# A change to a kernel

A Trainium2 kernel in raw Bass. Each change is traced through the code before it is run; then its result is given, and at the end why.

## The inputs

From the reference program:

~~~python
kernel_name = 'mk_seq_preln_d1_jaxref_r2_7b48f2'
_drawn_inputs = setup_inputs
def setup_inputs(seed: int=0):
    np.random.seed(seed)
    _w = jnp.asarray
    def _L0_attn_setup():
        import jax, jax.numpy as jnp
        import numpy as np
        D_MODEL = 512
        D_STATE = 128
        key = jax.random.key(seed)
        ks = jax.random.split(key, 16)
        dm, ds = (D_MODEL, D_STATE)
        def lin(kw, kb, out_f, in_f):
            bound = 1.0 / np.sqrt(in_f)
            W = jax.random.uniform(kw, (out_f, in_f), jnp.float32, -bound, bound)
            b = jax.random.uniform(kb, (out_f,), jnp.float32, -bound, bound)
            return (W, b)
        x = jax.random.normal(ks[0], (8, 1024, dm), jnp.float32)
        A = jax.random.normal(ks[1], (ds, ds), jnp.float32) * 0.05
        B_w, B_b = lin(ks[2], ks[3], ds, dm)
        C_w, C_b = lin(ks[4], ks[5], dm, ds)
        D_w, D_b = lin(ks[6], ks[7], dm, dm)
        s_w1, s_b1 = lin(ks[8], ks[9], dm // 2, dm)
        s_w2, s_b2 = lin(ks[10], ks[11], ds, dm // 2)
        g_w, g_b = lin(ks[12], ks[13], dm, dm)
        return {'x': x, 'A': A, 'B_w': B_w, 'B_b': B_b, 'C_w': C_w, 'C_b': C_b, 'D_w': D_w, 'D_b': D_b, 's_w1': s_w1, 's_b1': s_b1, 's_w2': s_w2, 's_b2': s_b2, 'g_w': g_w, 'g_b': g_b}
    _L0_attn_in = _L0_attn_setup()
    def _L0_ffn_setup():
        import jax, jax.numpy as jnp
        import numpy as np
        B, S, H, E = (2, 4096, 512, 8)
        SCALE = 0.5
        key = jax.random.key(seed)
        k1, k2 = jax.random.split(key)
        x = jax.random.normal(k1, (B, S, H), dtype=jnp.float32)
        gate_w = jax.random.normal(k2, (E, H), dtype=jnp.float32) * 0.02
        coeff = SCALE * (1.0 + 0.05 * jnp.arange(E, dtype=jnp.float32))
        expert_w = coeff[:, None, None] * jnp.eye(H, dtype=jnp.float32)
        return {'x': x, 'gate_w': gate_w, 'expert_w': expert_w}
    _L0_ffn_in = _L0_ffn_setup()
    _d = {'L0_attn_x': _L0_attn_in['x'], 'L0_attn_A': _L0_attn_in['A'], 'L0_attn_B_w': _L0_attn_in['B_w'], 'L0_attn_B_b': _L0_attn_in['B_b'], 'L0_attn_C_w': _L0_attn_in['C_w'], 'L0_attn_C_b': _L0_attn_in['C_b'], 'L0_attn_D_w': _L0_attn_in['D_w'], 'L0_attn_D_b': _L0_attn_in['D_b'], 'L0_attn_s_w1': _L0_attn_in['s_w1'], 'L0_attn_s_b1': _L0_attn_in['s_b1'], 'L0_attn_s_w2': _L0_attn_in['s_w2'], 'L0_attn_s_b2': _L0_attn_in['s_b2'], 'L0_attn_g_w': _L0_attn_in['g_w'], 'L0_attn_g_b': _L0_attn_in['g_b'], 'L0_ffn_gate_w': _L0_ffn_in['gate_w'], 'L0_ffn_expert_w': _L0_ffn_in['expert_w']}
    _x0 = _d['L0_attn_x']
    _d['L0_attn_x'] = jax.random.normal(jax.random.fold_in(jax.random.key(seed), 1), (2, 4096, 512), dtype=_x0.dtype)
    del _x0
    return _d
def setup_inputs(seed=0):
    import zlib
    import numpy as np
    out = dict(_drawn_inputs(seed))
    spreads = {}
    factors = {'L0_attn_B_b': 8.0,
     'L0_attn_D_b': 4.368,
     'L0_attn_s_w1': 6.165,
     'L0_attn_s_b1': 46.174,
     'L0_attn_s_w2': 6.0,
     'L0_attn_s_b2': 64.0,
     'L0_attn_g_b': 8.0}
    for name, (base, spread) in spreads.items():
        noise = np.random.default_rng([zlib.crc32(name.encode()), seed]).standard_normal(out[name].shape)
        drawn = base * np.exp(spread * noise) if base else spread * noise
        out[name] = jnp.asarray(drawn.astype(out[name].dtype))
    for name, factor in factors.items():
        out[name] = (out[name] * factor).astype(out[name].dtype)
    return out
~~~

## The kernel

This version passes the check below. Parts that the changes do not touch are left out, as marked.

~~~python
import concourse.bass as bass
from concourse import mybir
from contextlib import ExitStack
def preln_ssm_moe_kernel(nc, x, A, B_w, B_b, C_w, C_b, D_w, D_b, s_w1, s_b1, s_w2, s_b2, g_w, g_b,
                         gate_w, expert_w, out):
    f32, f32r, bf16, i32 = mybir.dt.float32, mybir.dt.float32r, mybir.dt.bfloat16, mybir.dt.int32
    ALU, ACT, AX = mybir.AluOpType, mybir.ActivationFunctionType, mybir.AxisListType
    P = 128
    NB, S, D = x.shape
    NS = A.shape[0]
    DH = s_w1.shape[0]
    E = expert_w.shape[0]
    KD, KH = D // P, DH // P
    EPS = 1e-5
    TB = 512
    SB = TB // NB
    NT = TB // P
    NBLK = NB * S // TB
    LASTB = NBLK - 1
    J = 4
    CH = SB // J
    CW = CH * NB
    EC = (CH + 1) * NB
    KIN = J.bit_length() - 1
    LEVELS = [2 ** i for i in range(CH.bit_length())]
    NSTEP = 1 + KIN + len(LEVELS)
    POWERS = list(range(1, J + 1)) + [J * o for o in LEVELS[1:]]
    RW = D + 4
    MEAN, RSTD, TID = D, D + 1, D + 2
    REG = NB * S + P
    DUMMY = E * REG
    SLOTS = NB * S // P + E - 1
    OOB = NB * S
    RING = 3
    M = 4
    FULL = SLOTS // M
    SC_RANK, SC_COUNT, SC_TURN = 2 * NT * E, 4 * NT * E, 2 * P
    x_t = [x[n].rearrange("(b t p) d -> b p t d", t=SB // P, p=P) for n in range(NB)]
    out_rows = out.rearrange("n s d -> (n s) d")
    routed = nc.dram_tensor("routed_rows", (DUMMY + P, RW), f32, kind="Internal").ap()
    def wait(eng, sem, value):
        if not isinstance(value, int) or value > 0:
            eng.wait_ge(sem, value)
    with ExitStack() as keep:
        def psum(name):
            return keep.enter_context(nc.psum_tensor(name, [P, 512], f32))
        def sem(name):
            return keep.enter_context(nc.semaphore(name))
        def kb(name, shape, dt=f32):
            return keep.enter_context(nc.sbuf_tensor(name, shape, dt))
        Y = [psum(f"y{i}") for i in range(NT)]
        G, TP, SA, SC = psum("gates"), psum("turned"), psum("scan"), psum("scores")
        XT_BANKS = [SA, TP, SC, G]
# ... lines 54 to 89 left out
        with ExitStack() as main:
            def sb(name, shape, dt=f32):
                return main.enter_context(nc.sbuf_tensor(name, shape, dt))
            def pair(name, shape):
                return sb(name + "_hi", shape, f32r), sb(name + "_lo", shape, f32r)
            DwT, GwT = pair("DwT", [P, KD, D]), pair("GwT", [P, KD, D])
            s1T, s2T = pair("s1T", [P, KD, DH]), pair("s2T", [P, KH, NS])
            BwT, CwT = pair("BwT", [P, KD, NS]), pair("CwT", [P, D])
            AT = pair("A_powers", [P, len(POWERS), NS])
            bias_y, bias_g = sb("y_bias", [P, D]), sb("g_bias", [P, D])
            gbias = [sb(f"gated_bias{q}", [P, D]) for q in range(2)]
            b1, b2, bB = sb("s_b1_col", [P, KH]), sb("s_b2_col", [P, 1]), sb("B_b_col", [P, 1])
            xin, xn = sb("x_in", [P, NT, D]), sb("x_norm", [P, NT, D])
            xT = pair("xT", [P, KD, TB])
            silu = sb("silu", [P, KH, TB])
            sT = pair("siluT", [P, KH, TB])
            sel = sb("select", [P, TB])
# ... lines 107 to 109 left out
        with ExitStack() as later:
            We = [later.enter_context(nc.sbuf_tensor("expert" + h, [P, E, KD, D], f32r)) for h in ("_hi", "_lo")]
        z2 = z[:].rearrange("p j c n -> p (j c n)")
        powT, powP = xn2[:].rearrange("p t d -> p (t d)"), gate[:].rearrange("p t d -> p (t d)")
        bias_c = gbias[0]
        raw_C, raw_A, raw_gate = silu[:, 0, :], silu[:, 1, 0:NS], z2[0:E, :]
        S_ = {}
        for name in ("bias_loaded cols_loaded aux_loaded xin_loaded consts_made consts2_made pad_made ident_made "
                     "bias_sum w_turned w_hi w_lo pow_psum pow_copied pow_hi pow_lo "
                     "stats1 mv1_ready ve1_ready rstd1_ready xn_ready xT_psum xT_hi xT_lo "
                     "s1_psum s1_sig silu_ready silu_hi silu_lo bt_psum s2_psum sel_ready "
                     "scan_psum scan_sum scan_hi scan_lo down_psum h_sum h_hi h_lo carry_ready "
# ... lines 122 to 133 left out
        def counted_waits(eng, *waits):
            waits = [(sem, v if isinstance(v, int) else eng.to_reg(v)) for sem, v in waits]
            eng.wait_ge(S_["ident_made"], 1)
            for sem, v in waits:
                wait(eng, sem, v)
        def by_block(bank):
            return bank[:].rearrange("p (k t) -> p k t", k=KD)
        def token_order(t):
            return t[:].rearrange("p (n c j) -> p j c n", n=NB, j=J)
        JOBS = []
        for k in range(KD):
            JOBS.append((0, [(raw[:, 0, f, k * P:(k + 1) * P], f * P, P) for f in range(KH)], DH,
                         [h[:, k, :] for h in s1T]))
        JOBS.append((0, [(raw[:, 0, 2, k * P:(k + 1) * P], k * NS, P) for k in range(KD)], KD * NS,
                     [h[:].rearrange("p k n -> p (k n)") for h in BwT]))
# ... lines 149 to 157 left out
        RAW_NEED = [48, 16, 16]
        PREP_BANKS = Y + [G, TP, SA]
        def job_view(j):
            _, _, n, dst = JOBS[j]
            bank = PREP_BANKS[j % len(PREP_BANKS)][:, 0:n]
            return bank.rearrange("p (k e) -> p k e", e=E) if len(dst[0].shape) == 3 else bank
        PK = [1] + [2 ** i for i in range(1, POWERS[-1].bit_length() - 1)]
        def tslot(k):
            i = POWERS.index(k)
            return powT[:, i * NS:(i + 1) * NS]
        def pslot(k):
            i = PK.index(k)
            return raw_A if k == 1 else powP[:, i * NS:(i + 1) * NS]
        ROUNDS = [[("T", 1, 0, 0)], [("T", 2, 1, 1), ("P", 2, 1, 1)],
# ... lines 172 to 174 left out
        PREP = []
        for n in range(max(len(JOBS), len(ROUNDS))):
            PREP += [("job", n)] * (n < len(JOBS)) + [("pow", n)] * (n < len(ROUNDS))
        EBANKS = [G] + Y
        NE = E * KD
        NEB = len(EBANKS)
        E_STEPS = [5, 8, 10, 15]
        def by_pool(n):
            return n < KD or n % 3 == 0
        def pool_count(n):
            return sum(map(by_pool, range(n)))
        def dve_count(n):
            return n - pool_count(n)
        def turn_bank(b, i):
            return SA if isinstance(b, int) and b == LASTB and i % 2 else TP
        block = keep.enter_context(nc.Block())
        @block.sync
        def _(sp):
            def load_x(b):
                wait(sp, S_["xn_ready"], NT * b)
                for n in range(NB):
                    sp.dma_start(xin[:, 2 * n:2 * n + 2, :], x_t[n][b] if isinstance(b, int)
                                 else x_t[n][bass.ds(b, 1)].rearrange("o p t d -> p (o t) d")
                                 ).then_inc(S_["xin_loaded"], 16)
            def load_residual(b, q, turn):
                wait(sp, rows_sent[q], 16 * NT * turn)
                for n in range(NB):
                    sp.dma_start(xrow[q][:, 2 * n:2 * n + 2, 0:D], x_t[n][b] if isinstance(b, int)
                                 else x_t[n][bass.ds(b, 1)].rearrange("o p t d -> p (o t) d")
                                 ).then_inc(xres_loaded[q], 16)
            def load_expert(e):
                sp.dma_start(raw[:, e % RING], expert_w[e].rearrange("(f p) d -> p f d", p=P)
                             ).then_inc(raw_loaded[e % RING], 16)
# ... lines 208 to 229 left out
            load_residual(LASTB, 1, NBLK // 2 - 1)
            def load_experts(first, end):
                for e in range(first, end):
                    sp.wait_ge(S_["expert_turned"], KD * (e - RING + 1))
                    load_expert(e)
            load_experts(RING, RING + E_STEPS[3] // KD)
            sp.wait_ge(S_["ends_ready"], 1)
            for e in range(E):
                end = sp.value_load(end_rows[0:1, e:e + 1], min_val=0, max_val=DUMMY - P)
                sp.dma_start(routed[bass.ds(end, P), :], padrow[:]).then_inc(S_["pad_sent"], 16)
            load_experts(RING + E_STEPS[3] // KD, E)
            for q in range(2):
# ... lines 242 to 244 left out
            def load_slot(s, m):
                row = sp.value_load(slot_row[0:1, bass.ds(s, 1)], min_val=0, max_val=DUMMY)
                wait(sp, S_["slot_result"], s - M + 1)
                wait(sp, S_["slot_ids"], s - M + 1)
                sp.dma_start(rows[m], routed[bass.ds(row, P), :]).then_inc(row_loaded[m], 16)
# ... lines 250 to 257 left out
        def _(pool):
# ... lines 259 to 280 left out
            def rstd1(b):
                counted_waits(pool, (S_["mv1_ready"], b + 1))
                nc.gpsimd.tensor_scalar(ve1[:], mv1[:, :, 1], EPS, None, ALU.add).then_inc(S_["ve1_ready"], 1)
                pool.wait_ge(S_["ve1_ready"], b + 1)
                wait(pool, S_["xn_ready"], NT * b)
                nc.gpsimd.tensor_tensor(rs1[:], ve1[:], mhalf[:], ALU.pow).then_inc(S_["rstd1_ready"], 1)
            def residual(b, q):
                for i in range(NT):
                    pool.wait_ge(S_["biased"], NT * b + i + 1)
                    pool.wait_ge(S_["yg_ready"], NT * b + i + 1)
                    nc.gpsimd.tensor_tensor(xrow[q][:, i, 0:D], xrow[q][:, i, 0:D], gate[:, i, :],
                                            ALU.add).then_inc(S_["x1_ready"], 1)
            def rstd2(b, q):
                row_i = xrow[q][:].bitcast(i32)[:, :, TID]
                counted_waits(pool, (S_["mv2_ready"], b + 1))
                nc.gpsimd.tensor_scalar(ve2[:], mv2[:, :, 1], EPS, None, ALU.add).then_inc(S_["ve2_ready"], 1)
                nc.gpsimd.tensor_copy(xrow[q][:, :, MEAN], mv2[:, :, 0]).then_inc(S_["mean_copied"], 1)
                pool.wait_ge(S_["ve2_ready"], b + 1)
                nc.gpsimd.tensor_tensor(xrow[q][:, :, RSTD], ve2[:], mhalf[:], ALU.pow).then_inc(S_["rstd2_ready"], 1)
                counted_waits(pool, (S_["ids_ready"], b + 2))
                nc.gpsimd.tensor_scalar(row_i, row_i, float(2 * SB), None, ALU.add).then_inc(S_["ids_ready"], 1)
            def scatter(b, q):
                counted_waits(pool, (S_["dest_ready"], b + 1), (S_["rstd2_ready"], b + 1),
                              (S_["mean_copied"], b + 1), (S_["ids_ready"], b + 3))
                for i in range(NT):
                    nc.gpsimd.indirect_dma_start(
                        out=routed, out_offset=bass.IndirectOffsetOnAxis(ap=dest[q][:, i:i + 1], axis=0),
                        in_=xrow[q][:, i, :], in_offset=None).then_inc(rows_sent[q], 16)
            def bias(b, q, turn, i):
                if i == 0:
                    pool.wait_ge(xres_loaded[q], 16 * NB * (turn + 1))
                pool.wait_ge(S_["gate_ready"], NT * b + i + 1)
                wait(pool, S_["biased"], NT * b + i - 1)
                nc.gpsimd.tensor_tensor(gbias[i % 2][:], gate[:, i, :], bias_y[:], ALU.mult
                                        ).then_inc(S_["bias_gated"], 1)
                pool.wait_ge(S_["bias_gated"], NT * b + i + 1)
                nc.gpsimd.tensor_tensor(xrow[q][:, i, 0:D], xrow[q][:, i, 0:D], gbias[i % 2][:], ALU.add
                                        ).then_inc(S_["biased"], 1)
            def body(b, q, turn):
                if not (isinstance(b, int) and b == 0):
                    residual(b - 1, 1 - q)
                    rstd2(b - 1, 1 - q)
                if not (isinstance(b, int) and b == LASTB):
                    rstd1(b + 1)
                if not (isinstance(b, int) and b < 2):
                    scatter(b - 2, q)
                for i in range(NT):
                    bias(b, q, turn, i)
            pool.wait_ge(S_["bias_sum"], 1)
            rstd1(0)
# ... lines 331 to 336 left out
            scatter(LASTB - 1, 0)
            def experts(first, end):
                for n in filter(by_pool, range(first, end)):
                    pool.wait_ge(S_["expert_hi"], n + 1)
                    pool.wait_ge(S_["expert_full"], pool_count(n) + 1)
                    hi, lo = We[0][:, n // KD, n % KD, :], We[1][:, n // KD, n % KD, :]
                    nc.gpsimd.tensor_tensor(lo, lo.bitcast(f32), hi.bitcast(f32), ALU.subtract
                                            ).then_inc(S_["expert_lo_pool"], 1)
# ... lines 345 to 349 left out
            def slot_base(s, m, turn):
                counted_waits(pool, (row_loaded[m], 16 * (turn + 1)), (out_sent[m], 16 * turn))
                nc.gpsimd.tensor_copy(ids[m][:], rows[m].bitcast(i32)[:, TID:TID + 1]).then_inc(S_["slot_ids"], 1)
                pool.wait_ge(S_["slot_norm"], s + 1)
                nc.gpsimd.tensor_tensor(rows[m][:, 0:D], rows[m][:, 0:D], rnorm[m], ALU.add
                                        ).then_inc(S_["slot_base"], 1)
            def slot_store(s, m):
                counted_waits(pool, (S_["slot_result"], s + 1), (S_["slot_ids"], s + 1))
                nc.gpsimd.indirect_dma_start(
                    out=out_rows, out_offset=bass.IndirectOffsetOnAxis(ap=ids[m][:, 0:1], axis=0),
                    in_=res[m], in_offset=None, bounds_check=OOB - 1, oob_is_err=False
                ).then_inc(out_sent[m], 16)
            def slot(s, m, turn):
                slot_base(s, m, turn)
                if not (isinstance(s, int) and s == 0):
                    slot_store(s - 1, (m - 1) % M)
            for m in range(M):
# ... lines 367 to 376 left out
        def _(act):
# ... lines 378 to 384 left out
            for m in range(KH):
                act.dma_start(b1[:, m:m + 1], s_b1[m * P:(m + 1) * P].unsqueeze(1)).then_inc(S_["cols_loaded"], 16)
            act.dma_start(b2[:], s_b2.unsqueeze(1)).then_inc(S_["cols_loaded"], 16)
            act.dma_start(bB[:], B_b.unsqueeze(1)).then_inc(S_["cols_loaded"], 16)
# ... lines 389 to 395 left out
                    copied += len(ROUNDS[n])
                else:
                    act.wait_ge(S_["w_turned"], n + 1)
                    nc.scalar.activation(JOBS[n][3][0], job_view(n), ACT.Copy).then_inc(S_["w_hi"], 1)
            act.wait_ge(S_["pow_copied"], copied)
            nc.scalar.activation(AT[0][:].rearrange("p k s -> p (k s)"), powT[:, 0:len(POWERS) * NS],
                                 ACT.Copy).then_inc(S_["pow_hi"], 1)
            act.wait_ge(S_["cols_loaded"], 16 * (KH + 2))
            def tail_hi(b, i):
                act.wait_ge(S_["x2T_psum"], NT * b + i + 1)
                nc.scalar.activation(x2T[0][:, :, i % 2 * P:(i % 2 + 1) * P], by_block(turn_bank(b, i)), ACT.Copy
                                     ).then_inc(S_["x2T_hi"], 1)
            def scoresT(b, pair):
                act.wait_ge(S_["scoresT_psum"], 2 * b + pair + 1)
                nc.scalar.activation(scT[:], SC[0:2 * E, SC_TURN:], ACT.Copy).then_inc(S_["scoresT_ready"], 1)
            def gates(b, i):
                act.wait_ge(S_["g_sum"], NT * b + i + 1)
                nc.scalar.activation(gate[:, i, :], gate[:, i, :], ACT.Sigmoid).then_inc(S_["gate_ready"], 1)
            def body(b):
                tail = not (isinstance(b, int) and b == 0)
                for i in range(NT):
                    act.wait_ge(S_["xT_psum"], NT * b + i + 1)
                    nc.scalar.activation(xT[0][:, :, i * P:(i + 1) * P], by_block(XT_BANKS[i]), ACT.Copy
                                         ).then_inc(S_["xT_hi"], 1)
                for m in range(KH):
                    act.wait_ge(S_["s1_psum"], KH * b + m + 1)
                    wait(act, S_["silu_lo"], KH * (b - 1) + m + 1)
                    nc.scalar.activation(silu[:, m, :], (G, TP)[m][:], ACT.Sigmoid, bias=b1[:, m:m + 1]
                                         ).then_inc(S_["s1_sig"], 1)
                    act.wait_ge(S_["silu_ready"], KH * b + m + 1)
                    nc.scalar.activation(sT[0][:, m, :], silu[:, m, :], ACT.Copy).then_inc(S_["silu_hi"], 1)
                act.wait_ge(S_["s2_psum"], b + 1)
                nc.scalar.activation(sel[:], SC[:], ACT.Sigmoid, bias=b2[:]).then_inc(S_["sel_ready"], 1)
                if tail:
                    tail_hi(b - 1, 0)
                    tail_hi(b - 1, 1)
                    scoresT(b - 1, 0)
                    tail_hi(b - 1, 2)
                gates(b, 0)
                if tail:
                    tail_hi(b - 1, 3)
                    scoresT(b - 1, 1)
                gates(b, 1)
                act.wait_ge(S_["h_sum"], b + 1)
                nc.scalar.activation(token_order(hT[0]), z[:], ACT.Copy).then_inc(S_["h_hi"], 1)
                gates(b, 2)
                gates(b, 3)
            body(0)
            body(1)
            with act.Fori(2, NBLK) as b:
                body(b)
            def experts(first, end):
                for n in range(first, end):
                    act.wait_ge(S_["expert_turned"], n + 1)
                    nc.scalar.activation(We[0][:, n // KD, n % KD, :], EBANKS[n % NEB][:], ACT.Copy
                                         ).then_inc(S_["expert_hi"], 1)
                    if by_pool(n):
                        nc.scalar.activation(We[1][:, n // KD, n % KD, :].bitcast(f32), EBANKS[n % NEB][:], ACT.Copy
                                             ).then_inc(S_["expert_full"], 1)
# ... lines 455 to 461 left out
            def slot_hi(s, q):
                act.wait_ge(S_["slot_turned"], s + 1)
                wait(act, S_["slot_psum"], s - 1)
                nc.scalar.activation(x2T[0][:, :, q * P:(q + 1) * P], by_block((TP, SC)[q]), ACT.Copy).then_inc(S_["slot_hi"], 1)
            for s in range(M):
                slot_hi(s, s % 2)
# ... lines 468 to 473 left out
        def _(dve):
            def ln1_stats(b, i):
                if i == 0:
                    dve.wait_ge(S_["xin_loaded"], 16 * NB * (b + 1))
                nc.vector.bn_stats(st1[:, i, :], xin[:, i, :]).then_inc(S_["stats1"], 1)
            def ln1_mv(b):
                counted_waits(dve, (S_["stats1"], NT * (b + 1)), (S_["rstd1_ready"], b))
                for i in range(NT):
                    ins = nc.vector.bn_aggr(mv1[:, i, :], st1[:, i, :])
                ins.then_inc(S_["mv1_ready"], 1)
            def normalise1(b, first=0, end=NT):
                dve.wait_ge(S_["rstd1_ready"], b + 1)
                dve.wait_ge(S_["mv1_ready"], b + 1)
                wait(dve, S_["xT_psum"], NT * b)
                for i in range(first, end):
                    nc.vector.tensor_scalar(xn[:, i, :], xin[:, i, :], mv1[:, i, 0:1], rs1[:, i:i + 1],
                                            ALU.subtract, ALU.mult).then_inc(S_["xn_ready"], 1)
# ... lines 491 to 504 left out
            def split(hi, lo, src, n):
                dve.wait_ge(S_["scan_sum"], n)
                nc.vector.tensor_copy(hi, src).then_inc(S_["scan_hi"], 1)
                dve.wait_ge(S_["scan_hi"], n)
                nc.vector.tensor_tensor(lo, src, hi.bitcast(f32), ALU.subtract).then_inc(S_["scan_lo"], 1)
            def inside(b, k):
                n = NSTEP * b + 2 + k
                o = 2 ** k * CW
                dve.wait_ge(S_["scan_psum"], (NSTEP - 1) * b + k + 1)
                nc.vector.tensor_tensor(z2[:, o:], SA[:, o:], z2[:, o:], ALU.add).then_inc(S_["scan_sum"], 1)
                if k < KIN - 1:
                    split(zp[0][:, o:], zp[1][:, o:], z2[:, o:], n)
                else:
                    split(endp[0][:, NB:], endp[1][:, NB:], z2[:, (J - 1) * CW:], n)
                    nc.vector.tensor_copy(ends[:, NB:], z2[:, (J - 1) * CW:]).then_inc(S_["carry_ready"], 1)
            def over(b, l):
                n = NSTEP * b + 2 + KIN + l
                o = LEVELS[l] * NB
                dve.wait_ge(S_["scan_psum"], (NSTEP - 1) * b + KIN + l + 1)
                if l == 0:
                    dve.wait_ge(S_["carry_ready"], 3 * b + 1)
                nc.vector.tensor_tensor(ends[:, o:], SA[:, o:EC], ends[:, o:], ALU.add).then_inc(S_["scan_sum"], 1)
                split(endp[0][:, o:], endp[1][:, o:], ends[:, o:], n)
            def gate_sum(b, i):
                dve.wait_ge(S_["g_psum"], NT * b + i + 1)
                wait(dve, S_["x1_ready"], NT * (b - 1) + i + 1)
                nc.vector.tensor_tensor(gate[:, i, :], G[:], bias_g[:], ALU.add).then_inc(S_["g_sum"], 1)
            def gated(b):
                for i in range(NT):
                    dve.wait_ge(S_["y_psum"], NT * b + i + 1)
                    dve.wait_ge(S_["bias_gated"], NT * b + i + 1)
                    nc.vector.tensor_tensor(gate[:, i, :], Y[i][:], gate[:, i, :], ALU.mult
                                            ).then_inc(S_["yg_ready"], 1)
            def ln2_stats(b, q, i):
                dve.wait_ge(S_["x1_ready"], NT * b + i + 1)
                nc.vector.bn_stats(st2[:, i, :], xrow[q][:, i, 0:D]).then_inc(S_["stats2"], 1)
            def ln2_mv(b):
                counted_waits(dve, (S_["stats2"], NT * (b + 1)), (S_["rstd2_ready"], b), (S_["mean_copied"], b))
                for i in range(NT):
                    ins = nc.vector.bn_aggr(mv2[:, i, :], st2[:, i, :])
                ins.then_inc(S_["mv2_ready"], 1)
            def normalise2(b, q):
                dve.wait_ge(S_["rstd2_ready"], b + 1)
                dve.wait_ge(S_["mean_copied"], b + 1)
                wait(dve, S_["x2T_psum"], NT * b)
                for i in range(NT):
                    nc.vector.tensor_scalar(xn2[:, i, :], xrow[q][:, i, 0:D], xrow[q][:, i, MEAN:MEAN + 1],
                                            xrow[q][:, i, RSTD:RSTD + 1], ALU.subtract, ALU.mult
                                            ).then_inc(S_["xn2_ready"], 1)
            def tail_lo(b, i):
                dve.wait_ge(S_["x2T_hi"], NT * b + i + 1)
                hi, lo = [h[:, :, i % 2 * P:(i % 2 + 1) * P] for h in x2T]
                nc.vector.tensor_tensor(lo, by_block(turn_bank(b, i)), hi.bitcast(f32), ALU.subtract
                                        ).then_inc(S_["x2T_lo"], 1)
            def choose(b):
                dve.wait_ge(S_["scores_psum"], 2 * b + 2)
                nc.vector.tensor_reduce(scores[:], SC[:, 0:SC_RANK].rearrange("p (t h e) -> p t e h", h=2, e=E),
                                        AX.X, ALU.add).then_inc(S_["scores_ready"], 1)
                dve.wait_ge(S_["scores_ready"], b + 1)
                nc.vector.tensor_reduce(top[:], scores[:], AX.X, ALU.max).then_inc(S_["top_ready"], 1)
                dve.wait_ge(S_["top_ready"], b + 1)
                nc.vector.tensor_tensor(hit[:], scores[:], top[:].unsqueeze(2).to_broadcast([P, NT, E]), ALU.is_ge
                                        ).then_inc(S_["hit_ready"], 1)
                dve.wait_ge(S_["hit_ready"], b + 1)
                nc.vector.scalar_tensor_tensor(cand[:], hit[:], -float(E), e_iota[:], ALU.mult, ALU.add
                                               ).then_inc(S_["cand_ready"], 1)
                dve.wait_ge(S_["cand_ready"], b + 1)
                nc.vector.tensor_reduce(best[:], cand[:], AX.X, ALU.min).then_inc(S_["best_ready"], 1)
                dve.wait_ge(S_["best_ready"], b + 1)
                nc.vector.tensor_scalar(bounded[:], best[:], -1.0, float(E), ALU.min, ALU.add
                                        ).then_inc(S_["bounded_ready"], 1)
                dve.wait_ge(S_["bounded_ready"], b + 1)
                nc.vector.tensor_tensor(onehot[:], e_iota[:], bounded[:].unsqueeze(2).to_broadcast([P, NT, E]),
# ... lines 578 to 582 left out
                nc.vector.tensor_tensor(pos[:], ranks, run[:].unsqueeze(1).to_broadcast([P, NT, E]), ALU.add
                                        ).then_inc(S_["pos_ready"], 1)
                dve.wait_ge(S_["pos_ready"], b + 1)
                nc.vector.tensor_tensor(picked[:], pos[:], onehot[:], ALU.mult).then_inc(S_["picked_ready"], 1)
                nc.vector.tensor_tensor(run[:], SC[:, SC_COUNT:SC_COUNT + E], run[:], ALU.add
                                        ).then_inc(S_["run_ready"], 1)
                dve.wait_ge(S_["picked_ready"], b + 1)
                nc.vector.tensor_reduce(dest_f[:], picked[:], AX.X, ALU.add).then_inc(S_["destf_ready"], 1)
                dve.wait_ge(S_["destf_ready"], b + 1)
                wait(dve, rows_sent[q], 16 * NT * turn)
                nc.vector.tensor_copy(dest[q][:], dest_f[:]).then_inc(S_["dest_ready"], 1)
            def body(b, q, turn):
                tail = not (isinstance(b, int) and b == 0)
                ahead = not (isinstance(b, int) and b == LASTB)
                old, oldq, oldturn = b - 1, 1 - q, turn - (1 - q)
                for i in range(NT):
                    dve.wait_ge(S_["xT_hi"], NT * b + i + 1)
                    nc.vector.tensor_tensor(xT[1][:, :, i * P:(i + 1) * P], by_block(XT_BANKS[i]),
                                            xT[0][:, :, i * P:(i + 1) * P].bitcast(f32), ALU.subtract
                                            ).then_inc(S_["xT_lo"], 1)
                if tail:
                    gated(old)
                if ahead:
                    ln1_stats(b + 1, 0)
                    ln1_stats(b + 1, 1)
                for m in range(KH):
                    dve.wait_ge(S_["s1_sig"], KH * b + m + 1)
                    nc.vector.scalar_tensor_tensor(silu[:, m, :], (G, TP)[m][:], b1[:, m:m + 1], silu[:, m, :],
                                                   ALU.add, ALU.mult).then_inc(S_["silu_ready"], 1)
                    if tail:
                        ln2_stats(old, oldq, 2 * m)
                    dve.wait_ge(S_["silu_hi"], KH * b + m + 1)
                    nc.vector.tensor_tensor(sT[1][:, m, :], silu[:, m, :], sT[0][:, m, :].bitcast(f32),
                                            ALU.subtract).then_inc(S_["silu_lo"], 1)
                    if tail:
                        ln2_stats(old, oldq, 2 * m + 1)
                if tail:
                    ln2_mv(old)
                if ahead:
                    ln1_stats(b + 1, 2)
                    ln1_stats(b + 1, 3)
                    ln1_mv(b + 1)
                if tail:
                    normalise2(old, oldq)
                dve.wait_ge(S_["sel_ready"], b + 1)
                dve.wait_ge(S_["bt_psum"], b + 1)
                for n in range(NB):
                    cols = slice(n * SB, (n + 1) * SB)
                    ins = nc.vector.scalar_tensor_tensor(
                        z[:, :, :, n].rearrange("p j c -> p c j"), SA[:, cols].rearrange("p (c j) -> p c j", j=J),
                        bB[:], sel[:, cols].rearrange("p (c j) -> p c j", j=J), ALU.add, ALU.mult)
                ins.then_inc(S_["scan_sum"], 1)
                split(zp[0][:], zp[1][:], z2, NSTEP * b + 1)
                if tail:
                    tail_lo(old, 0)
                inside(b, 0)
                inside(b, 1)
                if tail:
                    tail_lo(old, 1)
                over(b, 0)
                gate_sum(b, 0)
                over(b, 1)
                if tail:
                    tail_lo(old, 2)
                over(b, 2)
                if ahead:
                    normalise1(b + 1, 0, 1)
                over(b, 3)
                if tail:
                    tail_lo(old, 3)
                over(b, 4)
                gate_sum(b, 1)
                over(b, 5)
                if ahead:
                    normalise1(b + 1, 1, NT)
                over(b, 6)
                gate_sum(b, 2)
                if tail:
                    choose(old)
                dve.wait_ge(S_["down_psum"], b + 1)
                nc.vector.tensor_tensor(z2, SA[:], z2, ALU.add).then_inc(S_["h_sum"], 1)
                dve.wait_ge(S_["h_hi"], b + 1)
                nc.vector.tensor_tensor(token_order(hT[1]), z[:], token_order(hT[0]).bitcast(f32), ALU.subtract
                                        ).then_inc(S_["h_lo"], 1)
                nc.vector.tensor_copy(ends[:, 0:NB], ends[:, CH * NB:]).then_inc(S_["carry_ready"], 1)
                for h in endp:
                    ins = nc.vector.tensor_copy(h[:, 0:NB], h[:, CH * NB:].bitcast(f32))
                ins.then_inc(S_["carry_ready"], 1)
                if tail:
                    place(old, oldq, oldturn)
                gate_sum(b, 3)
            dve.wait_ge(S_["cols_loaded"], 16 * (KH + 2))
# ... lines 675 to 680 left out
            body(LASTB, 1, NBLK // 2 - 1)
            def experts(first, end):
                for n in filter(lambda n: not by_pool(n), range(first, end)):
                    dve.wait_ge(S_["expert_hi"], n + 1)
                    nc.vector.tensor_tensor(We[1][:, n // KD, n % KD, :], EBANKS[n % NEB][:],
                                            We[0][:, n // KD, n % KD, :].bitcast(f32), ALU.subtract
                                            ).then_inc(S_["expert_lo"], 1)
# ... lines 688 to 696 left out
            experts(0, E_STEPS[0])
            normalise2(LASTB, 1)
            for pair in range(2):
                tail_lo(LASTB, 2 * pair)
# ... lines 701 to 707 left out
            def then(ins):
                steps[0] += 1
                ins.then_inc(S_["table_step"], 1)
                dve.wait_ge(S_["table_step"], steps[0])
# ... lines 712 to 730 left out
            def slot_norm(s, m, turn):
                dve.wait_ge(row_loaded[m], 16 * (turn + 1))
                wait(dve, S_["slot_turned"], s - M + 1)
                wait(dve, S_["slot_base"], s - M + 1)
                nc.vector.tensor_scalar(rnorm[m], rows[m][:, 0:D], rows[m][:, MEAN:MEAN + 1],
                                        rows[m][:, RSTD:RSTD + 1], ALU.subtract, ALU.mult
                                        ).then_inc(S_["slot_norm"], 1)
            def slot_lo(s, q):
                dve.wait_ge(S_["slot_hi"], s + 1)
                hi, lo = [h[:, :, q * P:(q + 1) * P] for h in x2T]
                nc.vector.tensor_tensor(lo, by_block((TP, SC)[q]), hi.bitcast(f32), ALU.subtract).then_inc(S_["slot_lo"], 1)
            def slot_sum(s, m, turn):
                dve.wait_ge(S_["slot_psum"], s + 1)
                dve.wait_ge(S_["slot_base"], s + 1)
                wait(dve, out_sent[m], 16 * turn)
                nc.vector.tensor_tensor(res[m], Y[m % 2][:], rows[m][:, 0:D], ALU.add).then_inc(S_["slot_result"], 1)
            def slot(s, m, turn):
                slot_lo(s, m % 2)
                if not (isinstance(s, int) and s == SLOTS - 1):
                    slot_norm(s + 1, (m + 1) % M, turn + (m + 1) // M)
                if not (isinstance(s, int) and s == 0):
                    slot_sum(s - 1, (m - 1) % M, turn - (m == 0))
            slot_norm(0, 0, 0)
# ... lines 754 to 760 left out
            slot_sum(SLOTS - 1, (SLOTS - 1) % M, (SLOTS - 1) // M)
        @block.tensor
        def _(pe):
            def mm3(dst, left, right, first=True, last=True):
                nc.tensor.matmul(dst, left[0], right[0], start=first, stop=False)
                nc.tensor.matmul(dst, left[0], right[1], start=False, stop=False)
                return nc.tensor.matmul(dst, left[1], right[0], start=False, stop=last)
            pe.wait_ge(S_["ident_made"], 1)
            pe.wait_ge(S_["aux_loaded"], 48)
            copied = 0
            for what, n in PREP:
                if what == "pow":
                    wait(pe, S_["pow_copied"], copied)
                    for i, (side, k, a, m) in enumerate(ROUNDS[n]):
                        dst = SC[:, i * NS:(i + 1) * NS]
                        if a == 0:
                            ins = nc.tensor.transpose(dst, raw_A, ident[:])
                        elif side == "T":
                            ins = nc.tensor.matmul(dst, pslot(a), tslot(m), start=True, stop=True)
                        else:
                            ins = nc.tensor.matmul(dst, tslot(a), pslot(m), start=True, stop=True)
                    ins.then_inc(S_["pow_psum"], 1)
                    copied += len(ROUNDS[n])
                else:
                    r, turns, _, _ = JOBS[n]
                    if r is not None:
                        pe.wait_ge(raw_loaded[r], RAW_NEED[r])
                    if n >= len(PREP_BANKS):
                        pe.wait_ge(S_["w_lo"], n + 1 - len(PREP_BANKS))
                    for src, at, rows_in in turns:
                        ins = nc.tensor.transpose(PREP_BANKS[n % len(PREP_BANKS)][:, at:at + rows_in], src,
                                                  ident[0:rows_in, 0:rows_in])
                    ins.then_inc(S_["w_turned"], 1)
# ... lines 794 to 796 left out
            def dense(dst, i, w, part, closed):
                for k in (0, 1) if part == 0 else (2, 3):
                    ins = mm3(dst[:], [h[:, k, i * P:(i + 1) * P] for h in xT], [h[:, k, :] for h in w],
                              first=(k == 0), last=closed and k == KD - 1)
                return ins
            def gates(b, i, part):
                if part == 0 and i > 0:
                    pe.wait_ge(S_["g_sum"], NT * b + i)
                ins = dense(G, i, GwT, part, True)
                if part == 1:
                    ins.then_inc(S_["g_psum"], 1)
            def y_dense(b, i, part):
                if part == 0:
                    wait(pe, S_["yg_ready"], NT * (b - 1) + i + 1)
                dense(Y[i], i, DwT, part, False)
            def y_state(b):
                pe.wait_ge(S_["h_lo"], b + 1)
                for i in range(NT):
                    mm3(Y[i][:], [h[:, i * P:(i + 1) * P] for h in hT], [h[:] for h in CwT], first=False
                        ).then_inc(S_["y_psum"], 1)
            def tail_turn(b, i):
                pe.wait_ge(S_["xn2_ready"], NT * b + i + 1)
                bank = turn_bank(b, i)
                if i > 0 and turn_bank(b, i - 1) is bank:
                    pe.wait_ge(S_["x2T_lo"], NT * b + i)
                elif i > 1:
                    pe.wait_ge(S_["x2T_lo"], NT * b + i - 1)
                for k in range(KD):
                    ins = nc.tensor.transpose(bank[:, k * P:(k + 1) * P], xn2[:, i, k * P:(k + 1) * P], ident[:])
                ins.then_inc(S_["x2T_psum"], 1)
            def tail_scores(b, pair):
                pe.wait_ge(S_["x2T_lo"], NT * b + 2 * pair + 2)
                hi, lo = x2T
                for k in range(KD):
                    if k == KD - 1:
                        for kl in range(KD):
                            nc.tensor.matmul(SC[0:E, SC_TURN:], gateT[:, kl, 0, :], lo[:, kl, :], start=False, stop=False)
                    ins = nc.tensor.matmul(SC[0:2 * E, SC_TURN:], gateT[:, k].rearrange("p h e -> p (h e)"), hi[:, k, :],
                                           start=(k == 0), stop=(k == KD - 1))
                ins.then_inc(S_["scoresT_psum"], 1)
            def tail_back(b, pair):
                counted_waits(pe, (S_["scoresT_ready"], 2 * b + pair + 1))
                for i in range(2):
                    at = (2 * pair + i) * 2 * E
                    ins = nc.tensor.transpose(SC[:, at:at + 2 * E], scT[:, i * P:(i + 1) * P], ident[0:2 * E, 0:2 * E])
                ins.then_inc(S_["scores_psum"], 1)
            def tail_ranks(b):
                pe.wait_ge(S_["onehot_ready"], b + 1)
                for i in range(NT):
                    dst = SC[:, SC_RANK + i * E:SC_RANK + (i + 1) * E]
                    for before in range(i):
                        nc.tensor.matmul(dst, ones[:], onehot[:, before, :], start=(before == 0), stop=False)
                    nc.tensor.matmul(dst, tri[:], onehot[:, i, :], start=(i == 0), stop=True)
                for i in range(NT):
                    ins = nc.tensor.matmul(SC[:, SC_COUNT:SC_COUNT + E], ones[:], onehot[:, i, :],
                                           start=(i == 0), stop=(i == NT - 1))
                ins.then_inc(S_["rank_psum"], 1)
            def power(k):
                return [h[:, POWERS.index(k), :] for h in AT]
            def inside(b, k):
                o = 2 ** k
                pe.wait_ge(S_["scan_lo"], NSTEP * b + 1 + k)
                mm3(SA[:, o * CW:], power(o), [h[:, 0:(J - o) * CW] for h in zp]).then_inc(S_["scan_psum"], 1)
            def over(b, l):
                o = LEVELS[l]
                pe.wait_ge(S_["scan_lo"], NSTEP * b + 1 + KIN + l)
                if l == 0:
                    wait(pe, S_["carry_ready"], 3 * b)
                mm3(SA[:, o * NB:EC], power(J * o), [h[:, 0:(CH + 1 - o) * NB] for h in endp]
                    ).then_inc(S_["scan_psum"], 1)
            def down(b):
                pe.wait_ge(S_["scan_lo"], NSTEP * (b + 1))
                for j in range(J):
                    ins = mm3(SA[:, j * CW:(j + 1) * CW], power(j + 1), [h[:, 0:CW] for h in endp])
                ins.then_inc(S_["down_psum"], 1)
            def body(b):
                tail = not (isinstance(b, int) and b == 0)
                free = ((S_["h_sum"], b), (S_["x2T_lo"], NT * (b - 1)), (S_["run_ready"], b - 1), (S_["g_sum"], NT * b))
                for i in range(NT):
                    pe.wait_ge(S_["xn_ready"], NT * b + i + 1)
                    wait(pe, *free[i])
                    for k in range(KD):
                        ins = nc.tensor.transpose(XT_BANKS[i][:, k * P:(k + 1) * P],
                                                  xn[:, i, k * P:(k + 1) * P], ident[:])
                    ins.then_inc(S_["xT_psum"], 1)
                if tail:
                    y_state(b - 1)
                pe.wait_ge(S_["xT_lo"], NT * (b + 1))
                for m in range(KH):
                    for k in range(KD):
                        ins = mm3((G, TP)[m][:], [h[:, k, m * P:(m + 1) * P] for h in s1T],
                                  [h[:, k, :] for h in xT], first=(k == 0), last=(k == KD - 1))
                    ins.then_inc(S_["s1_psum"], 1)
                for k in range(KD):
                    ins = mm3(SA[:], [h[:, k, :] for h in BwT], [h[:, k, :] for h in xT],
                              first=(k == 0), last=(k == KD - 1))
                ins.then_inc(S_["bt_psum"], 1)
                y_dense(b, 0, 0)
                y_dense(b, 0, 1)
                pe.wait_ge(S_["silu_lo"], KH * (b + 1))
                for m in range(KH):
                    ins = mm3(SC[:], [h[:, m, :] for h in s2T], [h[:, m, :] for h in sT],
                              first=(m == 0), last=(m == KH - 1))
                ins.then_inc(S_["s2_psum"], 1)
                y_dense(b, 1, 0)
                y_dense(b, 1, 1)
                if isinstance(b, int) and b == 0:
                    pe.wait_ge(S_["pow_lo"], 1)
                if tail:
                    tail_turn(b - 1, 0)
                inside(b, 0)
                gates(b, 0, 0)
                if tail:
                    tail_turn(b - 1, 1)
                inside(b, 1)
                gates(b, 0, 1)
                over(b, 0)
                y_dense(b, 2, 0)
                if tail:
                    tail_scores(b - 1, 0)
                    tail_turn(b - 1, 2)
                over(b, 1)
                y_dense(b, 2, 1)
                over(b, 2)
                gates(b, 1, 0)
                if tail:
                    tail_turn(b - 1, 3)
                    tail_back(b - 1, 0)
                over(b, 3)
                gates(b, 1, 1)
                over(b, 4)
                y_dense(b, 3, 0)
                if tail:
                    tail_scores(b - 1, 1)
                over(b, 5)
                gates(b, 2, 0)
                if tail:
                    tail_back(b - 1, 1)
                over(b, 6)
# ... lines 936 to 938 left out
                gates(b, 3, 0)
                if tail:
                    tail_ranks(b - 1)
                gates(b, 3, 1)
            body(0)
            body(1)
            with pe.Fori(2, NBLK) as b:
                body(b)
            def experts(first, end):
                for n in range(first, end):
                    e, k = n // KD, n % KD
                    pe.wait_ge(raw_loaded[e % RING], RAW_NEED[e % RING] + 16 * (e // RING + 1))
                    if n >= NEB and by_pool(n - NEB):
                        pe.wait_ge(S_["expert_full"], pool_count(n - NEB) + 1)
                    elif n >= NEB:
                        pe.wait_ge(S_["expert_lo"], dve_count(n - NEB) + 1)
                    for f in range(KD):
                        ins = nc.tensor.transpose(EBANKS[n % NEB][:, f * P:(f + 1) * P],
                                                  raw[:, e % RING, f, k * P:(k + 1) * P], ident[:])
                    ins.then_inc(S_["expert_turned"], 1)
# ... lines 959 to 964 left out
            for pair in range(2):
                tail_turn(LASTB, 2 * pair)
                tail_turn(LASTB, 2 * pair + 1)
                experts(E_STEPS[pair], E_STEPS[pair + 1])
                tail_scores(LASTB, pair)
# ... lines 970 to 979 left out
            def slot_turn(s, m):
                bank = (TP, SC)[m % 2]
                pe.wait_ge(S_["slot_norm"], s + 1)
                wait(pe, S_["slot_lo"], s - 1)
                for k in range(KD):
                    ins = nc.tensor.transpose(bank[:, k * P:(k + 1) * P], rnorm[m][:, k * P:(k + 1) * P], ident[:])
                ins.then_inc(S_["slot_turned"], 1)
            def slot_product(s, m):
                first = pe.value_load(slot_expert[0:1, bass.ds(s, 1)], min_val=0, max_val=(E - 1) * KD * D)
                pe.wait_ge(S_["slot_lo"], s + 1)
                wait(pe, S_["slot_result"], s - 1)
                for k in range(KD):
                    for a, w in ((0, 0), (0, 1), (1, 0)):
                        ins = nc.tensor.matmul(Y[m % 2][:], x2T[a][:, k, m % 2 * P:(m % 2 + 1) * P], flat[w][:, bass.ds(first + k * D, D)],
                                               start=(k == 0 and a == 0 and w == 0), stop=(k == KD - 1 and a == 1))
                ins.then_inc(S_["slot_psum"], 1)
            def slot(s, m):
                slot_turn(s, m)
                if not (isinstance(s, int) and s == 0):
                    slot_product(s - 1, (m - 1) % M)
            for m in range(M):
# ... lines 1001 to 1007 left out
_INS = ["x", "A", "B_w", "B_b", "C_w", "C_b", "D_w", "D_b", "s_w1", "s_b1", "s_w2", "s_b2", "g_w", "g_b"]
_NAMES = ["L0_attn_" + n for n in _INS] + ["L0_ffn_gate_w", "L0_ffn_expert_w"]
def kernel(**inputs):
    import numpy as np
    import concourse.bacc as bacc
    from concourse.bass_utils import run_bass_kernel_spmd
    nc = bacc.Bacc("TRN2", target_bir_lowering=False, num_devices=1)
    arrays, args = {}, []
    for name in _NAMES:
        a = np.ascontiguousarray(inputs[name])
        arrays[name] = a
        args.append(nc.dram_tensor(name, a.shape, mybir.dt.from_np(a.dtype), kind="ExternalInput").ap())
    shape = arrays["L0_attn_x"].shape
    args.append(nc.dram_tensor("out", shape, mybir.dt.float32, kind="ExternalOutput").ap())
# ... lines 1022 to 1025 left out
~~~

## The check

Each version is built for the chip and then run in the instruction-level simulator with its race detector on. The run must end, and the outputs must be finite and agree with the reference within bounds. A version can fail by a data race, a semaphore race, a deadlock, NaN or inf, wrong values, a read of memory that it has not written, or a refusal by the build. The simulator fills memory that was never written with NaN and refuses most reads of bytes that still belong to an earlier tile.

## Change 1, to the kernel above

~~~diff
--- before.py
+++ after.py
@@ -420,7 +420,7 @@
                 for m in range(KH):
                     act.wait_ge(S_["s1_psum"], KH * b + m + 1)
                     wait(act, S_["silu_lo"], KH * (b - 1) + m + 1)
-                    nc.scalar.activation(silu[:, m, :], (G, TP)[m][:], ACT.Sigmoid, bias=b1[:, m:m + 1]
+                    nc.scalar.activation(silu[:, m, :], (TP, G)[m][:], ACT.Sigmoid, bias=b1[:, m:m + 1]
                                          ).then_inc(S_["s1_sig"], 1)
                     act.wait_ge(S_["silu_ready"], KH * b + m + 1)
                     nc.scalar.activation(sT[0][:, m, :], silu[:, m, :], ACT.Copy).then_inc(S_["silu_hi"], 1)
@@ -543,11 +543,11 @@
                 for i in range(NT):
                     ins = nc.vector.bn_aggr(mv2[:, i, :], st2[:, i, :])
                 ins.then_inc(S_["mv2_ready"], 1)
-            def normalise2(b, q):
+            def normalise2(b, q, first=0, end=NT):
                 dve.wait_ge(S_["rstd2_ready"], b + 1)
                 dve.wait_ge(S_["mean_copied"], b + 1)
                 wait(dve, S_["x2T_psum"], NT * b)
-                for i in range(NT):
+                for i in range(first, end):
                     nc.vector.tensor_scalar(xn2[:, i, :], xrow[q][:, i, 0:D], xrow[q][:, i, MEAN:MEAN + 1],
                                             xrow[q][:, i, RSTD:RSTD + 1], ALU.subtract, ALU.mult
                                             ).then_inc(S_["xn2_ready"], 1)
@@ -607,7 +607,7 @@
                     ln1_stats(b + 1, 1)
                 for m in range(KH):
                     dve.wait_ge(S_["s1_sig"], KH * b + m + 1)
-                    nc.vector.scalar_tensor_tensor(silu[:, m, :], (G, TP)[m][:], b1[:, m:m + 1], silu[:, m, :],
+                    nc.vector.scalar_tensor_tensor(silu[:, m, :], (TP, G)[m][:], b1[:, m:m + 1], silu[:, m, :],
                                                    ALU.add, ALU.mult).then_inc(S_["silu_ready"], 1)
                     if tail:
                         ln2_stats(old, oldq, 2 * m)
@@ -623,7 +623,7 @@
                     ln1_stats(b + 1, 3)
                     ln1_mv(b + 1)
                 if tail:
-                    normalise2(old, oldq)
+                    normalise2(old, oldq, 0, 2)
                 dve.wait_ge(S_["sel_ready"], b + 1)
                 dve.wait_ge(S_["bt_psum"], b + 1)
                 for n in range(NB):
@@ -636,11 +636,15 @@
                 if tail:
                     tail_lo(old, 0)
                 inside(b, 0)
+                if tail:
+                    normalise2(old, oldq, 2, 3)
                 inside(b, 1)
                 if tail:
                     tail_lo(old, 1)
                 over(b, 0)
                 gate_sum(b, 0)
+                if tail:
+                    normalise2(old, oldq, 3, 4)
                 over(b, 1)
                 if tail:
                     tail_lo(old, 2)
@@ -881,11 +885,17 @@
                     ins.then_inc(S_["xT_psum"], 1)
                 if tail:
                     y_state(b - 1)
-                pe.wait_ge(S_["xT_lo"], NT * (b + 1))
+                pe.wait_ge(S_["xT_lo"], NT * b + 2)
                 for m in range(KH):
+                    pe.wait_ge(S_["xT_hi"], NT * (b + 1))
                     for k in range(KD):
-                        ins = mm3((G, TP)[m][:], [h[:, k, m * P:(m + 1) * P] for h in s1T],
-                                  [h[:, k, :] for h in xT], first=(k == 0), last=(k == KD - 1))
+                        for h in s1T:
+                            nc.tensor.matmul((TP, G)[m][:], h[:, k, m * P:(m + 1) * P], xT[0][:, k, :],
+                                             start=(k == 0 and h is s1T[0]), stop=False)
+                    pe.wait_ge(S_["xT_lo"], NT * (b + 1))
+                    for k in range(KD):
+                        ins = nc.tensor.matmul((TP, G)[m][:], s1T[0][:, k, m * P:(m + 1) * P], xT[1][:, k, :],
+                                               start=False, stop=(k == KD - 1))
                     ins.then_inc(S_["s1_psum"], 1)
                 for k in range(KD):
                     ins = mm3(SA[:], [h[:, k, :] for h in BwT], [h[:, k, :] for h in xT],
@@ -899,11 +909,11 @@
                               first=(m == 0), last=(m == KH - 1))
                 ins.then_inc(S_["s2_psum"], 1)
                 y_dense(b, 1, 0)
+                if tail:
+                    tail_turn(b - 1, 0)
                 y_dense(b, 1, 1)
                 if isinstance(b, int) and b == 0:
                     pe.wait_ge(S_["pow_lo"], 1)
-                if tail:
-                    tail_turn(b - 1, 0)
                 inside(b, 0)
                 gates(b, 0, 0)
                 if tail:
~~~

### Trace

1. The hunks, in order.
 - ACT `body`: the source of the first-layer Sigmoid goes from `(G, TP)[m]` to `(TP, G)[m]`.
 - DVE `normalise2` gains `first, end`, with defaults 0 and NT.
 - DVE `body`: the silu product reads `(TP, G)[m]`.
 - DVE `body`: the single `normalise2(old, oldq)` becomes `(0, 2)` in the old place, `(2, 3)` after `inside(b, 0)`, and `(3, 4)` after `gate_sum(b, 0)`. Touched: `xn2`, `xrow[oldq]`, `xn2_ready`, `x2T_psum`.
 - PE `body`: the first wait is `xT_lo >= NT*b + 2`. Per m there are a wait for `xT_hi`, eight products with `xT[0]`, a wait for all `xT_lo`, and four products with `xT[1]`, into TP then G.
 - PE `body`: `tail_turn(b - 1, 0)` moves between `y_dense(b, 1, 0)` and `y_dense(b, 1, 1)`.

2. Sizes: NB=2, S=4096, D=512, so TB=512, SB=256, NT=4, NBLK=16, KD=4; DH=256 gives KH=2. `XT_BANKS = [SA, TP, SC, G]`. CH=64, so there are seven `over` levels, 0 to 6.

3. Bank agreement. The PE writes `(TP, G)[m][:]`, and ACT and DVE read `(TP, G)[m][:]`. All three printed users were swapped, so each m has one bank on every engine.

4. Can the early products write TP while a transposed x is still being read from it? Tile i=1 of `xT` sits in TP. Its readers are the ACT copy that raises `xT_hi` to 4b+2 and the DVE subtraction that raises `xT_lo` to 4b+2. The PE has waited `xT_lo >= NT*b + 2` and `xT_hi >= NT*(b+1)` before the first product. For b=0 these are 2 and 4; for b=7, 30 and 32; for b=15, 62 and 64. Both readers are finished. Meanwhile DVE may still read SC and G (tiles 2 and 3), which are other banks, so no bank of TP's is shared with them.

5. Is G written too soon? m=1 begins after the m=0 pass has waited `xT_lo >= NT*(b+1)`, which covers DVE's read of G, and `xT_hi` covers ACT's. The old order put G first, which would have needed the full wait; the swap puts TP first, and TP needs only two counts. SA is overwritten by the `BwT` products later, past the full wait.

6. Operand readiness. The hi products read `xT[0][:, k, :]`, all 512 columns; the four ACT writes are covered by `xT_hi >= NT*(b+1)`. The lo products read `xT[1]`, covered by `xT_lo >= NT*(b+1)`. DVE writes `xT[1]` while the PE reads only `xT[0]`, a separate tensor from `pair`.

7. Arithmetic and flags. `mm3` made hi·hi, hi·lo and lo·hi. The new loops make s1hi·xhi and s1lo·xhi for four k, then s1hi·xlo for four k: the same twelve products. `start=(k == 0 and h is s1T[0])` is true once, on the first matmul to that bank; `pair` returns a tuple whose members are the objects iterated, so the identity test holds. By the Trainium skill's PSUM page the first matmul of a group clears the written bits of its bank and quadrants, and later ones add where the bits are set. No other start falls in TP between the hi and lo parts. The dtypes are those `mm3` used.

8. The early wait's position in the cycle: `y_state(b - 1)` precedes it, so DVE's `gated(old)`, which follows the four `xT_lo` writes, gets its `y_psum`. ACT's m=0 Sigmoid needs `s1_psum` 2b+1, which needs only `xT` counts. Nothing circular enters here.

9. Next writers of TP and G. `tail_turn(b-1, 0)` writes TP. It now stands after `y_dense(b, 1, 0)`, still below `pe.wait_ge(S_["silu_lo"], KH * (b + 1))`. `silu_lo` for m=0 follows, on DVE, the product that read TP; ACT's Sigmoid of TP precedes `s1_sig`, on which that product waited. So TP is free. G is next written by `gates(b, 0, 0)`, whose part 0 with i=0 has no wait of its own; the same `silu_lo` count, for m=1, covers both readers of G.

10. Does the moved turn deadlock? It waits `xn2_ready >= 4(b-1)+1`. DVE's `normalise2(old, oldq, 0, 2)` comes before DVE's waits on `sel_ready` and `bt_psum`. What precedes it needs both silu passes (`s1_psum`, issued), `ln2_mv` fed by the Pool `residual`, `rstd2`, and `ln1` work for b+1. None needs `y_dense(b, 1, 1)`, which increments nothing. `s2_psum` is also issued before the turn, so ACT's `sel` proceeds.

11. The delayed parts, trip b=1 (old=0). PE order: turn 0, inside 0, gates, turn 1 (needs `xn2_ready` 2, made by `(0, 2)`; `x2T_lo` 1 from `tail_lo(old, 0)`, ahead of DVE `inside(b, 0)`), inside 1, gates, over 0, `y_dense`, scores 0, turn 2, over 1. Turn 2 needs `xn2_ready` 3, made after DVE `inside(b, 0)`, whose `scan_psum` comes from PE inside 0. It also needs `x2T_lo` 2 from `tail_lo(old, 1)`, before DVE over 0.

12. Turn 3 stands after PE over 2 and needs `xn2_ready` 4. DVE `(3, 4)` stands after `gate_sum(b, 0)`, which needs `g_psum` from `gates(b, 0, 1)`, issued before PE over 0. DVE over 1 comes afterwards and needs PE over 1, which is behind turn 2 only. Every arrow points backward, so no cycle. With b=15 the counts shift by 56 (`xn2_ready` 57 to 60), and `old`=14 keeps the TP bank.

13. Do later reads of `xrow[oldq]` meet a new writer? Its normalised parts are columns 0:D, MEAN and RSTD. The Pool's later write there is `row_i` in TID, another column. A reload of that buffer waits on `rows_sent`, raised by the `scatter` of that block, which waits `dest_ready >= old+1`. DVE raises that in `place(old, ...)` (partly left out, but the increment line is printed), after `(3, 4)` in its own queue. `rstd2(b)` writes the other buffer.

14. Overwriting `xn2`: each call waits `x2T_psum >= NT*old`, all four turns of the block before. The later calls may find the count already at 4·old+1 or +2; a larger count only satisfies the wait, and the turns read tiles 0 and 1 while DVE writes 2 or 3. The alias `powT` is consumed in preparation, and no write to `xn2` moved earlier. `normalise2(LASTB, 1)` keeps four tiles through the defaults, so 64 increments in all.

15. Semaphore clarity: `xT_hi` is raised only by ACT, `xT_lo` and `xn2_ready` only by DVE, each in queue order. The added register counts (NT*b+2, NT*(b+1), old+1) have forms already used on those engines. PE lines 936 to 938 are left out but sit after the altered region.

16. Weighing: no fault found. The riskiest new access is the hi product writing TP before DVE has finished all four tiles; `xT_lo >= NT*b + 2` with `xT_hi >= NT*(b+1)` closes it. The moved turn into TP is closed by `silu_lo`. The forecast is a pass, the small doubt resting on left-out lines.

Verdict before the run: it passes the check (chance of passing: 91 in 100).

### Result

The version passed the check.

## Why change 1 passed

A near version failed with a data race:

~~~text
PsumBankConflict: PSUM bank conflict (core 0): PE WRITE(gates) and the earlier DVE READ(gates) both use PSUM bank 4, partitions 0-31, and nothing orders them: the earlier instruction is DVE instruction #34 and engine PE is only synchronized with DVE instructions through #29.
Prior Instruction I-1556 : DVE TensorTensor wait:S[xT_hi]>=4 out=[dt.float32r@xT_lo_set+384:[[2048, 128], [512, 4], [1, 128]]] in=[dt.float32@gates_set:[[512, 128], [1, 512]], dt.float32@xT_hi_set+384:[[2048, 128], [512, 4], [1, 128]]] op=AluOpType.subtract  update:S[xT_lo]++1
[cut]
~~~

From that version to this one:

~~~diff
--- before.py
+++ after.py
@@ -421,5 +421,5 @@
                     act.wait_ge(S_["s1_psum"], KH * b + m + 1)
                     wait(act, S_["silu_lo"], KH * (b - 1) + m + 1)
-                    nc.scalar.activation(silu[:, m, :], (G, TP)[m][:], ACT.Sigmoid, bias=b1[:, m:m + 1]
+                    nc.scalar.activation(silu[:, m, :], (TP, G)[m][:], ACT.Sigmoid, bias=b1[:, m:m + 1]
                                          ).then_inc(S_["s1_sig"], 1)
                     act.wait_ge(S_["silu_ready"], KH * b + m + 1)
@@ -608,5 +608,5 @@
                 for m in range(KH):
                     dve.wait_ge(S_["s1_sig"], KH * b + m + 1)
-                    nc.vector.scalar_tensor_tensor(silu[:, m, :], (G, TP)[m][:], b1[:, m:m + 1], silu[:, m, :],
+                    nc.vector.scalar_tensor_tensor(silu[:, m, :], (TP, G)[m][:], b1[:, m:m + 1], silu[:, m, :],
                                                    ALU.add, ALU.mult).then_inc(S_["silu_ready"], 1)
                     if tail:
@@ -886,13 +886,14 @@
                 if tail:
                     y_state(b - 1)
+                pe.wait_ge(S_["xT_lo"], NT * b + 2)
                 for m in range(KH):
                     pe.wait_ge(S_["xT_hi"], NT * (b + 1))
                     for k in range(KD):
                         for h in s1T:
-                            nc.tensor.matmul((G, TP)[m][:], h[:, k, m * P:(m + 1) * P], xT[0][:, k, :],
+                            nc.tensor.matmul((TP, G)[m][:], h[:, k, m * P:(m + 1) * P], xT[0][:, k, :],
                                              start=(k == 0 and h is s1T[0]), stop=False)
                     pe.wait_ge(S_["xT_lo"], NT * (b + 1))
                     for k in range(KD):
-                        ins = nc.tensor.matmul((G, TP)[m][:], s1T[0][:, k, m * P:(m + 1) * P], xT[1][:, k, :],
+                        ins = nc.tensor.matmul((TP, G)[m][:], s1T[0][:, k, m * P:(m + 1) * P], xT[1][:, k, :],
                                                start=False, stop=(k == KD - 1))
                     ins.then_inc(S_["s1_psum"], 1)
~~~

The change could most easily have broken where the first layer's hi products start before DVE has taken all four lo parts of `xT`. The transposed tiles sit in `XT_BANKS = [SA, TP, SC, G]`, so tile 1 is in TP and tile 3 in G.

The near version began m=0 in G after `xT_hi >= NT * (b + 1)` alone. That covers ACT's copies, not DVE's subtractions. The message names this pair: PE write of `gates` against DVE instruction #34, the TensorTensor at offset `+384` (tile 3) reading `gates_set`, with PE synchronized with DVE only through #29.

This version starts in TP behind `pe.wait_ge(S_["xT_lo"], NT * b + 2)`. That count means DVE has finished tiles 0 and 1, so TP has no reader left. G comes second, after `xT_lo >= NT * (b + 1)` inside the m=0 pass. ACT and DVE use the same `(TP, G)[m]`.

The rule is that a PE write to a PSUM bank must be ordered after another engine's earlier read of the same bank and quadrant. It comes from the message, and the Trainium skill's PSUM page says the same of the chip. In the original kernel the full `xT_lo` wait ahead of both m protected G.

The trace in hindsight. The forecast was right; steps 4 and 5 decided it.

Step 8: "needs only `xT` counts". The products also queue behind `y_state(b - 1)`, whose `h_lo >= b` wait comes first.

Step 12: "behind turn 2 only". PE `over(b, 1)` also stands behind turns 0 and 1 and `tail_scores(b - 1, 0)`.

Step 14: "4·old+1 or +2" and "the turns read tiles 0 and 1". The `(3, 4)` call may find +3, since turn 2 needs only `xn2_ready` 4·old+3 and `x2T_lo` 4·old+2; turn 2 reads tile 2, and DVE writes 3. The tiles stay disjoint.

Step 13 partly rested on left-out lines of `place`. The result settles, for the simulator, the moved turn and the split `normalise2`.

To carry over. When products are started before every reader of a reused PSUM bank is done, list which tile sits in which bank, and check that the count waited for covers the last reader, on each engine, of the bank written first.
